# A change to a kernel

A Trainium2 kernel in raw Bass. Each change is traced through the code before it is run; then its result is given, and at the end why.

## The inputs

From the reference program:

~~~python
kernel_name = 'mk_conv_seq_d1_conv_nchw256_70c581'
~~~

The reference program's inputs, by name, type and shape:

~~~text
x: float32 [8, 256, 160, 160]
L0_conv_fusion_w: float32 [256, 1024]
L0_conv_fusion_b: float32 [256]
L0_conv_bn1_g: float32 [256]
L0_conv_bn1_b: float32 [256]
L0_conv_bn1_m: float32 [256]
L0_conv_bn1_v: float32 [256]
L0_conv_sa_w: float32 [1, 2, 7, 7]
L0_conv_ca_w1: float32 [16, 256]
L0_conv_ca_w2: float32 [256, 16]
L0_conv_proj_w: float32 [1024, 256]
L0_conv_proj_b: float32 [1024]
L0_conv_bn2_g: float32 [1024]
L0_conv_bn2_b: float32 [1024]
L0_conv_bn2_m: float32 [1024]
L0_conv_bn2_v: float32 [1024]
~~~

## The kernel

This version passes the check below.

~~~python
from contextlib import ExitStack
import concourse.bass as bass
from concourse import mybir
F32 = mybir.dt.float32
F32R = mybir.dt.float32r
BF16 = mybir.dt.bfloat16
ALU = mybir.AluOpType
ACT = mybir.ActivationFunctionType
AX = mybir.AxisListType
P = 128
EPS = 1e-5
ROWS = [5] * 16
EXTRA = 6
THIRD = 40
CPX = 800
class Slot:
    def __init__(self, k, tiles, lag, nt):
        self.k = k
        self.a = k < nt
        self.turn = 1 <= k <= nt
        self.c = lag <= k < nt + lag
        self.c_next = lag <= k + 1 < nt + lag
        self.load_next = k + 1 < nt
        self.load_second = k + 2 < nt
        self.b, self.t = divmod(k, tiles)
        self.u = k % 2
        self.kc = k - lag
        self.pc = self.kc % 2
        self.kn = self.kc + 1
        self.pn = self.kn % 2
        self.c_is_first = k == lag
        self.first_of_image = self.c and self.kc % tiles == 0
        self.next_is_first = self.c_next and self.kn % tiles == 0
        self.nb = self.b - 1
        self.phase = self.t if self.b >= 1 and self.t <= lag - tiles and self.nb < nt // tiles else None
def haar_block(nc, x, fusion_w, fusion_b, bn1_g, bn1_b, bn1_m, bn1_v, sa_w, ca_w1, ca_w2,
               proj_w, proj_b, bn2_g, bn2_b, bn2_m, bn2_v, out):
    B, C, H, W = x.shape
    H2, W2 = H // 2, W // 2
    CT = C // P
    TILES = len(ROWS)
    LAG = TILES + EXTRA
    NT = B * TILES
    RMAX = max(ROWS)
    PXM = RMAX * W2
    XPM = 4 * PXM
    NPX = H2 * W2
    RINGPX = 3 * THIRD * W2
    NCH = NPX // CPX
    HID = ca_w1.shape[0]
    OC = proj_w.shape[0]
    NB = OC // P
    KS = sa_w.shape[2]
    PAD = KS // 2
    HP = H2 + 2 * PAD
    NK = 2 * KS
    FIRST = [sum(ROWS[:t]) for t in range(TILES)]
    assert C == 2 * P and W2 == H2 <= P and sum(ROWS) == H2 == 2 * THIRD and PXM <= 512
    assert THIRD in FIRST and TILES % 2 == 0 and NPX % CPX == 0 and THIRD * W2 % CPX == 0 and NCH == 8
    x_v = x.rearrange("b (i p) h w -> b i p (h w)", p=P)
    out_v = out.rearrange("b (i p) h w -> b i p (h w)", p=P)
    sig_dram = nc.dram_tensor("sig_scratch", [1, NPX], F32, kind="Internal").ap()
    def px_of(k):
        return ROWS[k % TILES] * W2
    def ring_px(b, px, n):
        half, rest = divmod(px, THIRD * W2)
        at = (2 * b + half) % 3 * THIRD * W2 + rest
        return slice(at, at + n)
    def ring(k):
        b, t = divmod(k, TILES)
        return ring_px(b, FIRST[t] * W2, px_of(k))
    def dram(v, k, i):
        b, t = divmod(k, TILES)
        return v[b, i, :, 4 * FIRST[t] * W2:4 * (FIRST[t] + ROWS[t]) * W2]
    with ExitStack() as ctx:
        def sb(name, shape, dt=F32):
            return ctx.enter_context(nc.sbuf_tensor(name, shape, dt))
        def sem(name):
            return ctx.enter_context(nc.semaphore(name))
        fused = sb("fused", [P, CT, RINGPX])
        xin = sb("xin", [P, CT, XPM])
        x_hi = sb("x_hi", [P, CT, XPM], F32R)
        x_lo = sb("x_lo", [P, CT, XPM], F32R)
        xre = sb("xre", [P, 2, CT, XPM])
        wf_hi = sb("wf_hi", [P, CT, 4, C], F32R)
        wf_lo = sb("wf_lo", [P, CT, 4, C], F32R)
        wp_hi = sb("wp_hi", [P, CT, OC], F32R)
        wp_lo = sb("wp_lo", [P, CT, OC], F32R)
        y_hi = sb("y_hi", [P, 2, CT, PXM], F32R)
        y_lo = sb("y_lo", [P, 2, CT, PXM], F32R)
        relu = sb("relu", [P, 2, PXM])
        sd = sb("sd", [P, 2, 2 * PXM])
        cell = sb("cell", [P, XPM])
        mx = sb("mx", [P, 2, PXM])
        sm = sb("sm", [P, 2, PXM])
        sigb = sb("sigb", [P, 2, CPX])
        junk = sb("junk", [P, CPX], BF16)
        maps = sb("maps", [W2, 2, HP])
        band = sb("band", [W2, NK, W2])
        sig = sb("sig", [H2, W2])
        ident = sb("ident", [P, P])
        ones = sb("ones", [P, 2])
        eye_pad = sb("eye_pad", [W2, W2 + 2 * PAD])
        taps = sb("taps", [W2, NK * KS])
        mlp_w = sb("mlp_w", [P, 4, P])
        v1 = sb("v1", [P, 5, CT])
        v2 = sb("v2", [P, 5, NB])
        t1 = sb("t1", [P, 4, CT + NB])
        bias1 = t1[:, 3, 0:CT]
        bias2 = t1[:, 3, CT:CT + NB]
        nbias2 = sb("nbias2", [P, NB])
        both = sb("both", [P, 2, CT])
        part = sb("part", [P, 2, CT, NCH])
        pool = sb("pool", [P, CT, 2])
        hid = sb("hid", [P, 2])
        logit = sb("logit", [P, CT])
        ch = sb("ch", [P, CT])
        stage = xre[:, :, :, :].rearrange("p a b c -> p (a b c)")
        fw = stage[:, 0:CT * 4 * C].rearrange("p (t q c) -> p t q c", t=CT, q=4)
        fh = stage[:, 8 * C:8 * C + CT * 4 * C].rearrange("p (t q c) -> p t q c", t=CT, q=4)
        pw = stage[:, 16 * C:16 * C + NB * C].rearrange("p (t c) -> p t c", t=NB)
        tmp = cell[:, 0:4 * C].rearrange("p (q c) -> p q c", q=4)
        tmp2 = sigb[:, :, :].rearrange("p a b -> p (a b)")[:, 0:4 * C].rearrange("p (q c) -> p q c", q=4)
        m1 = mx[:, 0, 0:C]
        m2 = mx[:, 1, 0:CT * P].rearrange("p (t h) -> p t h", t=CT)
        pp = [ctx.enter_context(nc.psum_tensor(f"pp{j}", [P, 512], F32)) for j in range(4)]
        pf = [ctx.enter_context(nc.psum_tensor(f"pf{j}", [P, 512], F32)) for j in range(2)]
        pm = ctx.enter_context(nc.psum_tensor("pm", [P, 1024], F32))
        MEANS = 896
        w_landed = sem("w_landed")
        v_landed = sem("v_landed")
        mlp_landed = sem("mlp_landed")
        taps_landed = sem("taps_landed")
        m_zero = sem("m_zero")
        ident_ready = sem("ident_ready")
        pool_mem = sem("pool_mem")
        ones_ready = sem("ones_ready")
        var_ready = sem("var_ready")
        root_ready = sem("root_ready")
        dve_step = sem("dve_step")
        fh_ready = sem("fh_ready")
        pw_ready = sem("pw_ready")
        wf_psum = sem("wf_psum")
        wfhi_ready = sem("wfhi_ready")
        wflo_ready = sem("wflo_ready")
        wp_psum = sem("wp_psum")
        wphi_ready = sem("wphi_ready")
        wplo_ready = sem("wplo_ready")
        mlp_psum = sem("mlp_psum")
        mlp_ready = sem("mlp_ready")
        bias_ready = sem("bias_ready")
        band_pass = sem("band_pass")
        x_landed = [sem(f"x_landed{i}") for i in range(CT)]
        xhi_ready = [sem(f"xhi_ready{i}") for i in range(CT)]
        xlo_ready = [sem(f"xlo_ready{i}") for i in range(CT)]
        x_used0 = sem("x_used0")
        f_psum = sem("f_psum")
        f_ready = sem("f_ready")
        mx_ready = sem("mx_ready")
        sm_ready = sem("sm_ready")
        t_psum = sem("t_psum")
        map_ready = sem("map_ready")
        conv_psum = sem("conv_psum")
        sig_ready = sem("sig_ready")
        sig_stored = sem("sig_stored")
        sigb_landed = [sem(f"sigb_landed{p}") for p in range(2)]
        mult_done = sem("mult_done")
        csum_done = sem("csum_done")
        pool_ready = sem("pool_ready")
        hid_psum = sem("hid_psum")
        hid_ready = sem("hid_ready")
        logit_psum = sem("logit_psum")
        logit_ready = sem("logit_ready")
        ch_ready = sem("ch_ready")
        hi_ready = sem("hi_ready")
        lo_ready = sem("lo_ready")
        p_psum = sem("p_psum")
        r_ready = sem("r_ready")
        sd_ready = sem("sd_ready")
        cell_ready = sem("cell_ready")
        added_v = sem("added_v")
        added_p = sem("added_p")
        xre_landed = [[sem(f"xre_landed{p}{i}") for i in range(CT)] for p in range(2)]
        stored = [[sem(f"stored{p}{i}") for i in range(CT)] for p in range(2)]
        LL, LH, HL, HH = range(4)
        GATED = {1: (0, 1), 2: (2, 3), 3: (4, 5), 4: (6, 7)}
        LAST = LAG - TILES
        def need(eng, s, value):
            if value > 0:
                eng.wait_ge(s, value)
        slots = [Slot(k, TILES, LAG, NT) for k in range(NT + LAG)]
        def pairs(i, k):
            return xin[:, i, 0:4 * px_of(k)].rearrange("p (z w s) -> p s z w", w=W2, s=2)
        def halves(v, i, k):
            return v[:, i, 0:4 * px_of(k)].rearrange("p (s z w) -> p s z w", s=2, w=W2)
        def residual(eng, ops, kc, i, hand, added):
            g = 2 * kc + i
            n = 2 * px_of(kc)
            part_of = slice(hand * n, (hand + 1) * n)
            eng.wait_ge(xre_landed[kc % 2][i], 16 * (kc // 2 + 1))
            eng.wait_ge(cell_ready, 2 * (g + 1))
            x_part = xre[:, kc % 2, i, part_of]
            ops.tensor_tensor(x_part, x_part, cell[:, part_of], ALU.add).then_inc(added, 1)
        block = ctx.enter_context(nc.Block())
        @block.sync
        def _(sp):
            sp.dma_start(fw, fusion_w.rearrange("(t p) (q c) -> p t q c", p=P, q=4)).then_inc(w_landed, 16)
            with nc.allow_non_contiguous_dma(reason="per-channel vectors"):
                for i, v in enumerate((fusion_b, bn1_g, bn1_b, bn1_m, bn1_v)):
                    sp.dma_start(v1[:, i, :], v.rearrange("(t p) -> p t", p=P)).then_inc(v_landed, 16)
            for i in range(CT):
                sp.dma_start(xin[:, i, 0:4 * px_of(0)], dram(x_v, 0, i)).then_inc(x_landed[i], 16)
            with nc.allow_non_contiguous_dma(reason="per-channel vectors"):
                for i, v in enumerate((proj_b, bn2_g, bn2_b, bn2_m, bn2_v)):
                    sp.dma_start(v2[:, i, :], v.rearrange("(t p) -> p t", p=P)).then_inc(v_landed, 16)
            sp.dma_start(pw, proj_w.rearrange("(t p) c -> p t c", p=P)).then_inc(w_landed, 16)
            sp.wait_ge(m_zero, 2)
            sp.dma_start(m1[0:HID, :], ca_w1).then_inc(mlp_landed, 16)
            with nc.allow_non_contiguous_dma(reason="short rows"):
                sp.dma_start(m2[:, :, 0:HID], ca_w2.rearrange("(t p) h -> p t h", p=P)).then_inc(mlp_landed, 16)
            sp.dma_start(taps[:, :], sa_w.rearrange("o m y x -> o (m y x)").to_broadcast([W2, NK * KS])
                         ).then_inc(taps_landed, 16)
            def load_x(k, i):
                sp.wait_ge(xlo_ready[i], k)
                sp.dma_start(xin[:, i, 0:4 * px_of(k)], dram(x_v, k, i)).then_inc(x_landed[i], 16)
            def load_residual(kc, i):
                need(sp, stored[kc % 2][i], 16 * (kc // 2))
                sp.dma_start(xre[:, kc % 2, i, 0:4 * px_of(kc)], dram(x_v, kc, i)
                             ).then_inc(xre_landed[kc % 2][i], 16)
            def store(kc, i):
                sp.wait_ge(added_v, 2 * kc + i + 1)
                sp.wait_ge(added_p, 2 * kc + i + 1)
                sp.dma_start(dram(out_v, kc, i), xre[:, kc % 2, i, 0:4 * px_of(kc)]
                             ).then_inc(stored[kc % 2][i], 16)
            def load_sig(c):
                sp.dma_start(sigb[:, c % 2, :], sig_dram[:, c * CPX:(c + 1) * CPX].to_broadcast([P, CPX])
                             ).then_inc(sigb_landed[c % 2], 16)
            def reload(s, c):
                sp.wait_ge(mult_done, CT * (NCH * s.nb + c - 1))
                load_sig(c)
            def body(s):
                if s.phase == 1:
                    need(sp, mult_done, CT * NCH * s.nb)
                    sp.wait_ge(sig_ready, s.nb + 1)
                    sp.dma_start(sig_dram.rearrange("o (h w) -> (o h) w", w=W2), sig[:, :]
                                 ).then_inc(sig_stored, 16)
                    sp.wait_ge(sig_stored, 16 * (s.nb + 1))
                    load_sig(0)
                    load_sig(1)
                if s.load_second:
                    load_x(s.k + 2, 0)
                if s.c_next:
                    if s.kn == 0:
                        sp.wait_ge(wplo_ready, 4)
                        sp.wait_ge(wp_psum, 4)
                    load_residual(s.kn, 0)
                if s.phase in (2, 3, 4):
                    for c in GATED[s.phase]:
                        reload(s, c)
                if s.c and not s.c_is_first:
                    store(s.kc - 1, 1)
                if s.load_second:
                    load_x(s.k + 2, 1)
                if s.c_next:
                    load_residual(s.kn, 1)
                if s.c:
                    store(s.kc, 0)
            for i in range(CT):
                load_x(1, i)
            for s in slots:
                body(s)
            store(NT - 1, 1)
            for p in range(2):
                for i in range(CT):
                    sp.wait_ge(stored[p][i], 16 * (NT // 2))
        @block.gpsimd
        def _(gp):
            nc.gpsimd.memset(m1, 0.0).then_inc(m_zero, 1)
            nc.gpsimd.memset(mx[:, 1, 0:CT * P], 0.0).then_inc(m_zero, 1)
            nc.gpsimd.memset(ident[:, :], 0.0).then_inc(pool_mem, 1)
            nc.gpsimd.memset(eye_pad[:, :], 0.0).then_inc(pool_mem, 1)
            nc.gpsimd.memset(maps[:, :, :], 0.0).then_inc(ones_ready, 1)
            nc.gpsimd.memset(ones[:, :], 1.0).then_inc(ones_ready, 1)
            gp.wait_ge(pool_mem, 2)
            nc.gpsimd.affine_select(out=ident[:, :], in_=ident[:, :], compare_op=ALU.not_equal, fill=1.0,
                                    base=0, pattern=[[-1, P]], channel_multiplier=1).then_inc(ident_ready, 1)
            nc.gpsimd.affine_select(out=eye_pad[:, :], in_=eye_pad[:, :], compare_op=ALU.not_equal, fill=1.0,
                                    base=PAD, pattern=[[-1, W2 + 2 * PAD]], channel_multiplier=1
                                    ).then_inc(ident_ready, 1)
            def channel_sum(s):
                n = px_of(s.k)
                gp.wait_ge(f_ready, CT * (s.k + 1))
                gp.wait_ge(mx_ready, s.k + 1)
                need(gp, t_psum, s.k - 1)
                nc.gpsimd.tensor_tensor(sm[:, s.u, 0:n], fused[:, 0, ring(s.k)], fused[:, 1, ring(s.k)],
                                        ALU.add).then_inc(sm_ready, 1)
            def body(s):
                if s.c and not s.c_is_first:
                    if s.load_next:
                        gp.wait_ge(xlo_ready[0], s.k + 2)
                    residual(gp, nc.gpsimd, s.kc - 1, 1, 1, added_p)
                if s.a:
                    channel_sum(s)
                if s.c:
                    if s.load_next:
                        gp.wait_ge(xlo_ready[1], s.k + 2)
                    residual(gp, nc.gpsimd, s.kc, 0, 1, added_p)
            for s in slots:
                body(s)
            residual(gp, nc.gpsimd, NT - 1, 1, 1, added_p)
        @block.tensor
        def _(pe):
            pe.wait_ge(ident_ready, 1)
            pe.wait_ge(fh_ready, 8)
            for q in range(4):
                for i in range(CT):
                    for o in range(CT):
                        mm = pe.transpose(pp[q][:, (i * CT + o) * P:(i * CT + o + 1) * P],
                                          fh[:, o, q, i * P:(i + 1) * P], ident[:, :])
                mm.then_inc(wf_psum, 1)
            pe.wait_ge(pw_ready, 1)
            for q in range(4):
                bank = pf[q] if q < 2 else pm[:, (q - 2) * 512:(q - 1) * 512]
                for o in range(4):
                    mm = pe.transpose(bank[:, o * P:(o + 1) * P],
                                      pw[:, (q % 2) * 4 + o, (q // 2) * P:(q // 2 + 1) * P], ident[:, :])
                mm.then_inc(wp_psum, 1)
            pe.wait_ge(mlp_landed, 32)
            pe.wait_ge(wflo_ready, 1)
            for i in range(CT):
                pe.transpose(pp[0][:, i * P:(i + 1) * P], m1[:, i * P:(i + 1) * P], ident[:, :])
            for i in range(CT):
                mm = pe.transpose(pp[0][:, (CT + i) * P:(CT + i + 1) * P], m2[:, i, :], ident[:, :])
            mm.then_inc(mlp_psum, 1)
            pe.wait_ge(wflo_ready, 4)
            pe.wait_ge(wplo_ready, 4)
            pe.wait_ge(mlp_ready, 1)
            pe.wait_ge(ones_ready, 2)
            def project(s, i):
                g = 2 * s.kc + i
                n_px = px_of(s.kc)
                for n, j in enumerate((LH, LL, HH, HL)):
                    if j in (LH, HH):
                        need(pe, r_ready, 2 * g - 1 + n // 2)
                    else:
                        need(pe, sd_ready, 4 * g - 2 + n - 1)
                    cols = slice(j * C + i * P, j * C + (i + 1) * P)
                    for kt in range(CT):
                        for m, (w, y) in enumerate(((wp_hi, y_hi), (wp_lo, y_hi), (wp_hi, y_lo))):
                            mm = pe.matmul(pp[j][:, 0:n_px], w[:, kt, cols], y[:, s.pc, kt, 0:n_px],
                                           start=(kt == 0 and m == 0), stop=(kt == CT - 1 and m == 2))
                    mm.then_inc(p_psum, 1)
            def fusion(s, i):
                n_px = px_of(s.k)
                pe.wait_ge(xlo_ready[i], s.k + 1)
                xh, xl = (v[:, i, 0:4 * n_px].rearrange("p (s y e w) -> p s y e w", s=2, e=2, w=W2)
                          for v in (x_hi, x_lo))
                for q in range(4):
                    for o in range(CT):
                        if i == 0 and q == 0:
                            need(pe, f_ready, CT * (s.k - 1) + o + 1)
                        for m, (w, v) in enumerate(((wf_hi, xh), (wf_lo, xh), (wf_hi, xl))):
                            mm = pe.matmul(pf[o][:, 0:n_px].rearrange("p (y w) -> p y w", w=W2),
                                           w[:, i, q, o * P:(o + 1) * P], v[:, q % 2, :, q // 2, :],
                                           start=(i == 0 and q == 0 and m == 0),
                                           stop=(i == CT - 1 and q == 3 and m == 2))
                        if i == 0 and q == 3 and o == CT - 1:
                            mm.then_inc(x_used0, 1)
                        if i == CT - 1 and q == 3:
                            mm.then_inc(f_psum, 1)
            def turn(s):
                k = s.k - 1
                rows = ROWS[k % TILES]
                pe.wait_ge(mx_ready, k + 1)
                pe.wait_ge(sm_ready, k + 1)
                need(pe, map_ready, 2 * k)
                if s.phase == 1:
                    pe.wait_ge(sig_ready, s.nb + 1)
                if s.phase == LAST:
                    pe.wait_ge(logit_ready, s.nb + 1)
                for r in range(rows):
                    pe.transpose(pm[0:W2, r * P:(r + 1) * P], mx[:, k % 2, r * W2:(r + 1) * W2], ident[:, :])
                for r in range(rows):
                    mm = pe.matmul(pm[0:W2, MEANS + r:MEANS + r + 1], sm[:, k % 2, r * W2:(r + 1) * W2],
                                   ones[:, 0:1], start=True, stop=True)
                mm.then_inc(t_psum, 1)
            def body(s):
                if s.a:
                    fusion(s, 0)
                if s.phase == LAST:
                    pe.wait_ge(hid_ready, s.nb + 1)
                    for i in range(CT):
                        mm = pe.matmul(pm[:, 512 + 2 * i:514 + 2 * i], mlp_w[:, CT + i, :], hid[:, :],
                                       start=True, stop=True)
                    mm.then_inc(logit_psum, 1)
                    if s.a:
                        fusion(s, 1)
                    if s.turn:
                        turn(s)
                if s.c:
                    pe.wait_ge(lo_ready, CT * (s.kc + 1))
                    project(s, 0)
                if s.phase != LAST:
                    if s.turn:
                        turn(s)
                    if s.a:
                        fusion(s, 1)
                if s.c:
                    project(s, 1)
                if s.phase == 0:
                    pe.wait_ge(map_ready, 2 * s.k)
                    pe.wait_ge(band_pass, KS * NK)
                    for j in range(NK):
                        mm = pe.matmul(pm[0:H2, 0:W2], maps[:, j // KS, j % KS:j % KS + H2], band[:, j, :],
                                       start=(j == 0), stop=(j == NK - 1))
                    mm.then_inc(conv_psum, 1)
                if s.phase == LAST - 1:
                    pe.wait_ge(pool_ready, 2 * (s.nb + 1))
                    if s.turn:
                        pe.wait_ge(map_ready, 2 * s.k)
                    for i in range(CT):
                        mm = pe.matmul(pm[:, 0:2], mlp_w[:, i, :], pool[:, i, :],
                                       start=(i == 0), stop=(i == CT - 1))
                    mm.then_inc(hid_psum, 1)
            for s in slots:
                body(s)
        @block.scalar
        def _(act):
            def x_upper(k, i):
                act.wait_ge(x_landed[i], 16 * (k + 1))
                need(act, *((x_used0, k) if i == 0 else (f_psum, CT * k)))
                nc.scalar.activation(halves(x_hi, i, k), pairs(i, k), ACT.Copy).then_inc(xhi_ready[i], 1)
            act.wait_ge(var_ready, 2)
            nc.scalar.activation(t1[:, 1, :], t1[:, 0, :], ACT.Sqrt).then_inc(root_ready, 1)
            for q in range(4):
                act.wait_ge(wf_psum, q + 1)
                nc.scalar.activation(wf_hi[:, :, q, :], pp[q][:, :].rearrange("p (i o) -> p i o", i=CT),
                                     ACT.Copy).then_inc(wfhi_ready, 1)
            for i in range(CT):
                x_upper(0, i)
            for q in range(4):
                act.wait_ge(wp_psum, q + 1)
                bank = pf[q][:, :] if q < 2 else pm[:, (q - 2) * 512:(q - 1) * 512]
                nc.scalar.activation(wp_hi[:, q // 2, (q % 2) * 512:(q % 2 + 1) * 512], bank,
                                     ACT.Copy).then_inc(wphi_ready, 1)
            act.wait_ge(mlp_psum, 1)
            nc.scalar.activation(mlp_w[:, :, :].rearrange("p a b -> p (a b)"), pp[0][:, :],
                                 ACT.Copy).then_inc(mlp_ready, 1)
            act.wait_ge(bias_ready, 3)
            def relus(s, i):
                g = 2 * s.kc + i
                n_px = px_of(s.kc)
                for n, j in enumerate((LH, HH)):
                    act.wait_ge(p_psum, 4 * g + 1 + 2 * n)
                    need(act, sd_ready, 4 * g - 2 + 2 * n)
                    nc.scalar.activation(relu[:, n, 0:n_px], pp[j][:, 0:n_px], ACT.Relu,
                                         bias=bias2[:, j * CT + i:j * CT + i + 1]).then_inc(r_ready, 1)
            def chunk_means(s, c):
                act.wait_ge(mult_done, CT * (NCH * s.nb + c + 1))
                need(act, pool_ready, 2 * s.nb)
                for i in range(CT):
                    need(act, csum_done, CT * (NCH * s.nb + c) + i)
                    nc.scalar.activation(junk[:, :], fused[:, i, ring_px(s.nb, c * CPX, CPX)],
                                         ACT.Copy, scale=1.0 / NPX,
                                         accum_out=part[:, 0, i, c:c + 1]).then_inc(csum_done, 1)
            def upper(kc):
                n_px = px_of(kc)
                need(act, p_psum, 8 * (kc - 1))
                for i in range(CT):
                    nc.scalar.activation(y_hi[:, kc % 2, i, 0:n_px], fused[:, i, ring(kc)], ACT.Copy,
                                         scale=ch[:, i:i + 1]).then_inc(hi_ready, 1)
            def body(s):
                if s.phase == 1:
                    act.wait_ge(conv_psum, s.nb + 1)
                    need(act, sig_stored, 16 * s.nb)
                    nc.scalar.activation(sig[:, :], pm[0:H2, 0:W2], ACT.Sigmoid).then_inc(sig_ready, 1)
                if s.phase == LAST:
                    act.wait_ge(hid_psum, s.nb + 1)
                    nc.scalar.activation(hid[:, :], pm[:, 0:2], ACT.Relu).then_inc(hid_ready, 1)
                if s.load_next:
                    x_upper(s.k + 1, 0)
                if s.phase == LAST:
                    act.wait_ge(logit_ready, s.nb + 1)
                    nc.scalar.activation(ch[:, :], logit[:, :], ACT.Sigmoid).then_inc(ch_ready, 1)
                    act.wait_ge(ch_ready, s.nb + 1)
                    upper(s.kc)
                elif s.c:
                    relus(s, 0)
                if s.c_next and not s.next_is_first and s.phase != LAST:
                    upper(s.kn)
                for c in GATED.get(s.phase - 1, ()) if s.phase else ():
                    chunk_means(s, c)
                if s.a:
                    for o in range(CT):
                        act.wait_ge(f_psum, CT * s.k + o + 1)
                        nc.scalar.activation(fused[:, o, ring(s.k)], pf[o][:, 0:px_of(s.k)], ACT.Relu,
                                             bias=bias1[:, o:o + 1]).then_inc(f_ready, 1)
                if s.load_next:
                    x_upper(s.k + 1, 1)
                if s.phase == LAST:
                    relus(s, 0)
                    upper(s.kn)
                if s.c:
                    relus(s, 1)
            for s in slots:
                body(s)
        @block.vector
        def _(dve):
            steps = [0]
            def link(ins):
                steps[0] += 1
                ins.then_inc(dve_step, 1)
                dve.wait_ge(dve_step, steps[0])
            dve.wait_ge(v_landed, 160)
            nc.vector.tensor_scalar(t1[:, 0, 0:CT], v1[:, 4, :], EPS, None, ALU.add).then_inc(var_ready, 1)
            nc.vector.tensor_scalar(t1[:, 0, CT:], v2[:, 4, :], EPS, None, ALU.add).then_inc(var_ready, 1)
            dve.wait_ge(var_ready, 2)
            dve.wait_ge(root_ready, 1)
            link(nc.vector.reciprocal(t1[:, 2, :], t1[:, 1, :]))
            link(nc.vector.tensor_tensor(t1[:, 2, :], t1[:, 2, :], t1[:, 0, :], ALU.mult))
            link(nc.vector.scalar_tensor_tensor(t1[:, 1, :], t1[:, 1, :], 0.0, t1[:, 2, :], ALU.add, ALU.add))
            link(nc.vector.tensor_scalar(t1[:, 1, :], t1[:, 1, :], 0.5, None, ALU.mult))
            link(nc.vector.reciprocal(t1[:, 2, :], t1[:, 1, :]))
            for v, cols in ((v1, slice(0, CT)), (v2, slice(CT, CT + NB))):
                link(nc.vector.tensor_tensor(t1[:, 2, cols], t1[:, 2, cols], v[:, 1, :], ALU.mult))
                link(nc.vector.tensor_tensor(t1[:, 3, cols], v[:, 0, :], v[:, 3, :], ALU.subtract))
                link(nc.vector.tensor_tensor(t1[:, 3, cols], t1[:, 3, cols], t1[:, 2, cols], ALU.mult))
                link(nc.vector.tensor_tensor(t1[:, 3, cols], t1[:, 3, cols], v[:, 2, :], ALU.add))
            link(nc.vector.tensor_scalar(t1[:, 2, :], t1[:, 2, :], 0.5, None, ALU.mult))
            dve.wait_ge(w_landed, 16)
            for o in range(CT):
                w = tmp if o == 0 else tmp2
                link(nc.vector.tensor_scalar(w[:, :, :], fw[:, o, :, :], t1[:, 2, o:o + 1], None, ALU.mult))
                for j in range(2):
                    nc.vector.tensor_tensor(fw[:, o, 2 * j, :], w[:, 2 * j, :], w[:, 2 * j + 1, :], ALU.add)
                    ins = nc.vector.tensor_tensor(fw[:, o, 2 * j + 1, :], w[:, 2 * j, :], w[:, 2 * j + 1, :],
                                                  ALU.subtract)
                link(ins)
                for r in range(2):
                    nc.vector.tensor_tensor(fh[:, o, 2 * r, :], fw[:, o, r, :], fw[:, o, 2 + r, :], ALU.add
                                            ).then_inc(fh_ready, 1)
                    ins = nc.vector.tensor_tensor(fh[:, o, 2 * r + 1, :], fw[:, o, r, :], fw[:, o, 2 + r, :],
                                                  ALU.subtract)
                    ins.then_inc(fh_ready, 1)
            for q in range(4):
                dve.wait_ge(wfhi_ready, q + 1)
                nc.vector.tensor_tensor(wf_lo[:, :, q, :], pp[q][:, :].rearrange("p (i o) -> p i o", i=CT),
                                        wf_hi[:, :, q, :].bitcast(F32), ALU.subtract).then_inc(wflo_ready, 1)
            dve.wait_ge(w_landed, 32)
            for t in range(NB):
                ins = nc.vector.tensor_scalar(pw[:, t, :], pw[:, t, :], t1[:, 2, CT + t:CT + t + 1], None, ALU.mult)
            ins.then_inc(pw_ready, 1)
            link(nc.vector.tensor_scalar(bias2, bias2, 0.5, None, ALU.mult))
            nc.vector.tensor_scalar(nbias2[:, :], bias2, -1.0, None, ALU.mult).then_inc(bias_ready, 1)
            ll, hl = bias2[:, LL * CT:LL * CT + CT], bias2[:, HL * CT:HL * CT + CT]
            nc.vector.tensor_tensor(both[:, 0, :], ll, hl, ALU.add).then_inc(bias_ready, 1)
            nc.vector.tensor_tensor(both[:, 1, :], ll, hl, ALU.subtract).then_inc(bias_ready, 1)
            dve.wait_ge(bias_ready, 3)
            for q in range(4):
                dve.wait_ge(wphi_ready, q + 1)
                bank = pf[q][:, :] if q < 2 else pm[:, (q - 2) * 512:(q - 1) * 512]
                cols = slice((q % 2) * 512, (q % 2 + 1) * 512)
                nc.vector.tensor_tensor(wp_lo[:, q // 2, cols], bank, wp_hi[:, q // 2, cols].bitcast(F32),
                                        ALU.subtract).then_inc(wplo_ready, 1)
            def x_lower(k, i):
                dve.wait_ge(xhi_ready[i], k + 1)
                nc.vector.tensor_tensor(halves(x_lo, i, k), pairs(i, k), halves(x_hi, i, k).bitcast(F32),
                                        ALU.subtract).then_inc(xlo_ready[i], 1)
            for i in range(CT):
                x_lower(0, i)
            def bands(dx):
                for j in range(NK):
                    tap = taps[:, j * KS + dx:j * KS + dx + 1]
                    eye = eye_pad[:, dx:dx + W2]
                    if dx == 0:
                        ins = nc.vector.tensor_scalar(band[:, j, :], eye, tap, None, ALU.mult)
                    else:
                        if j == 0:
                            dve.wait_ge(band_pass, NK * dx)
                        ins = nc.vector.scalar_tensor_tensor(band[:, j, :], eye, tap, band[:, j, :],
                                                             ALU.mult, ALU.add)
                    ins.then_inc(band_pass, 1)
            def butterflies(s, i):
                g = 2 * s.kc + i
                n_px = px_of(s.kc)
                for n, j in enumerate((LL, HL)):
                    dve.wait_ge(p_psum, 4 * g + 2 + 2 * n)
                    dve.wait_ge(r_ready, 2 * g + 1 + n)
                    rows = sd[:, n, 0:2 * n_px].rearrange("p (y e w) -> p y e w", e=2, w=W2)
                    p = pp[j][:, 0:n_px].rearrange("p (y w) -> p y w", w=W2)
                    q = relu[:, n, 0:n_px].rearrange("p (y w) -> p y w", w=W2)
                    need(dve, cell_ready, 2 * g)
                    low = nbias2[:, j * CT + i:j * CT + i + 1]
                    nc.vector.scalar_tensor_tensor(rows[:, :, 0, :], p, low, q, ALU.max, ALU.add
                                                   ).then_inc(sd_ready, 1)
                    nc.vector.scalar_tensor_tensor(rows[:, :, 1, :], p, low, q, ALU.max, ALU.subtract
                                                   ).then_inc(sd_ready, 1)
            def cells(s, i):
                g = 2 * s.kc + i
                n_px = px_of(s.kc)
                dve.wait_ge(sd_ready, 4 * (g + 1))
                need(dve, added_v, g)
                need(dve, added_p, g)
                px = cell[:, 0:4 * n_px].rearrange("p (y w c) -> p y w c", w=W2, c=2)
                s0 = sd[:, 0, 0:2 * n_px].rearrange("p (y w) -> p y w", w=W2)
                s1 = sd[:, 1, 0:2 * n_px].rearrange("p (y w) -> p y w", w=W2)
                for c, op in enumerate((ALU.add, ALU.subtract)):
                    nc.vector.scalar_tensor_tensor(px[:, :, :, c], s0, both[:, c, i:i + 1], s1, ALU.add, op
                                                   ).then_inc(cell_ready, 1)
            def gate(s, c):
                dve.wait_ge(sigb_landed[c % 2], 16 * (NCH // 2 * s.nb + c // 2 + 1))
                if c == 0:
                    need(dve, pool_ready, 2 * s.nb)
                for i in range(CT):
                    f = fused[:, i, ring_px(s.nb, c * CPX, CPX)]
                    nc.vector.tensor_tensor_reduce(f, f, sigb[:, c % 2, :], 1.0, 0.0, ALU.mult, ALU.max,
                                                   part[:, 1, i, c:c + 1]).then_inc(mult_done, 1)
            def lower(kc):
                n_px = px_of(kc)
                for i in range(CT):
                    dve.wait_ge(hi_ready, CT * kc + i + 1)
                    nc.vector.scalar_tensor_tensor(y_lo[:, kc % 2, i, 0:n_px], fused[:, i, ring(kc)],
                                                   ch[:, i:i + 1], y_hi[:, kc % 2, i, 0:n_px].bitcast(F32),
                                                   ALU.mult, ALU.subtract).then_inc(lo_ready, 1)
            def channel_max(s):
                n_px = px_of(s.k)
                dve.wait_ge(f_ready, CT * (s.k + 1))
                need(dve, t_psum, s.k - 1)
                nc.vector.tensor_tensor(mx[:, s.u, 0:n_px], fused[:, 0, ring(s.k)], fused[:, 1, ring(s.k)],
                                        ALU.max).then_inc(mx_ready, 1)
            def spatial(s):
                t = (s.k - 1) % TILES
                rows = ROWS[t]
                at = slice(FIRST[t] + PAD, FIRST[t] + PAD + rows)
                dve.wait_ge(t_psum, s.k)
                nc.vector.tensor_reduce(maps[:, 1, at], pm[0:W2, 0:rows * P].rearrange("p (r c) -> p r c", r=rows),
                                        AX.X, ALU.max).then_inc(map_ready, 1)
                nc.vector.tensor_scalar(maps[:, 0, at], pm[0:W2, MEANS:MEANS + rows], 1.0 / C, None, ALU.mult
                                        ).then_inc(map_ready, 1)
            def body(s):
                ahead = s.phase == LAST
                if ahead:
                    if s.c and not s.c_is_first:
                        residual(dve, nc.vector, s.kc - 1, 1, 0, added_v)
                    dve.wait_ge(logit_psum, s.nb + 1)
                    nc.vector.tensor_reduce(logit[:, :], pm[:, 512:516].rearrange("p (i v) -> p i v", i=CT),
                                            AX.X, ALU.add).then_inc(logit_ready, 1)
                if s.load_next:
                    x_lower(s.k + 1, 0)
                if ahead:
                    lower(s.kc)
                if s.c and not ahead:
                    butterflies(s, 0)
                    if not s.c_is_first:
                        residual(dve, nc.vector, s.kc - 1, 1, 0, added_v)
                    cells(s, 0)
                if s.turn and not ahead:
                    spatial(s)
                if s.c_next and not s.next_is_first and not ahead:
                    lower(s.kn)
                if s.phase == LAST - 1:
                    dve.wait_ge(csum_done, CT * NCH * (s.nb + 1))
                    dve.wait_ge(mult_done, CT * NCH * (s.nb + 1))
                    nc.vector.tensor_reduce(pool[:, :, 0], part[:, 0, :, :], AX.X, ALU.add).then_inc(pool_ready, 1)
                    nc.vector.tensor_reduce(pool[:, :, 1], part[:, 1, :, :], AX.X, ALU.max).then_inc(pool_ready, 1)
                if s.a:
                    channel_max(s)
                if s.load_next:
                    x_lower(s.k + 1, 1)
                if ahead:
                    if s.turn:
                        spatial(s)
                    butterflies(s, 0)
                    cells(s, 0)
                    if s.c_next:
                        lower(s.kn)
                if s.c:
                    butterflies(s, 1)
                    residual(dve, nc.vector, s.kc, 0, 0, added_v)
                    cells(s, 1)
                if 1 <= s.k <= KS:
                    bands(s.k - 1)
                for c in GATED.get(s.phase, ()):
                    gate(s, c)
            dve.wait_ge(taps_landed, 16)
            dve.wait_ge(ident_ready, 2)
            for s in slots:
                body(s)
            residual(dve, nc.vector, NT - 1, 1, 0, added_v)
_INS = ["x"] + ["L0_conv_" + n for n in (
    "fusion_w", "fusion_b", "bn1_g", "bn1_b", "bn1_m", "bn1_v", "sa_w", "ca_w1", "ca_w2",
    "proj_w", "proj_b", "bn2_g", "bn2_b", "bn2_m", "bn2_v")]
def kernel(**inputs):
    import numpy as _np
    import concourse.bacc as _bacc
    from concourse import mybir as _mybir
    from concourse.bass_utils import run_bass_kernel_spmd as _run
    nc = _bacc.Bacc("TRN2", target_bir_lowering=False, num_devices=1, dynamic_dma_scratch_size=1024)
    arrays, args = {}, []
    for name in _INS:
        a = _np.ascontiguousarray(inputs[name])
        arrays[f"in_{name}_dram"] = a
        args.append(nc.dram_tensor(f"in_{name}_dram", a.shape, _mybir.dt.from_np(a.dtype), kind="ExternalInput").ap())
    shape = inputs["x"].shape
    args.append(nc.dram_tensor("out_0_dram", shape, _mybir.dt.float32, kind="ExternalOutput").ap())
    haar_block(nc, *args)
    r = _run(nc, [arrays], core_ids=[0])
    return r.results[0]["out_0_dram"]
~~~

## The check

Each version is built for the chip and then run in the instruction-level simulator with its race detector on. The run must end, and the outputs must be finite and agree with the reference within bounds. A version can fail by a data race, a semaphore race, a deadlock, NaN or inf, wrong values, a read of memory that it has not written, or a refusal by the build. The simulator fills memory that was never written with NaN and refuses most reads of bytes that still belong to an earlier tile.

## Change 1, to the kernel above

~~~diff
--- before.py
+++ after.py
@@ -79,11 +79,12 @@
             return ctx.enter_context(nc.semaphore(name))
         fused = sb("fused", [P, CT, RINGPX])
         xin = sb("xin", [P, CT, XPM])
-        x_hi = sb("x_hi", [P, CT, XPM], F32R)
-        x_lo = sb("x_lo", [P, CT, XPM], F32R)
+        x_hi = sb("x_hi", [P, XPM], F32R)
+        x_lo = sb("x_lo", [P, XPM], F32R)
         xre = sb("xre", [P, 2, CT, XPM])
-        wf_hi = sb("wf_hi", [P, CT, 4, C], F32R)
-        wf_lo = sb("wf_lo", [P, CT, 4, C], F32R)
+        wf_hi = sb("wf_hi", [P, 4, C], F32R)
+        wf_lo = sb("wf_lo", [P, 4, C], F32R)
+        wf = sb("wf", [P, 4, C])
         wp_hi = sb("wp_hi", [P, CT, OC], F32R)
         wp_lo = sb("wp_lo", [P, CT, OC], F32R)
         y_hi = sb("y_hi", [P, 2, CT, PXM], F32R)
@@ -151,8 +152,8 @@
         bias_ready = sem("bias_ready")
         band_pass = sem("band_pass")
         x_landed = [sem(f"x_landed{i}") for i in range(CT)]
-        xhi_ready = [sem(f"xhi_ready{i}") for i in range(CT)]
-        xlo_ready = [sem(f"xlo_ready{i}") for i in range(CT)]
+        xhi_ready = sem("xhi_ready")
+        xlo_ready = sem("xlo_ready")
         x_used0 = sem("x_used0")
         f_psum = sem("f_psum")
         f_ready = sem("f_ready")
@@ -189,10 +190,10 @@
             if value > 0:
                 eng.wait_ge(s, value)
         slots = [Slot(k, TILES, LAG, NT) for k in range(NT + LAG)]
-        def pairs(i, k):
-            return xin[:, i, 0:4 * px_of(k)].rearrange("p (z w s) -> p s z w", w=W2, s=2)
-        def halves(v, i, k):
-            return v[:, i, 0:4 * px_of(k)].rearrange("p (s z w) -> p s z w", s=2, w=W2)
+        def pairs(k):
+            return xin[:, 0, 0:4 * px_of(k)].rearrange("p (z w s) -> p s z w", w=W2, s=2)
+        def halves(v, k):
+            return v[:, 0:4 * px_of(k)].rearrange("p (s z w) -> p s z w", s=2, w=W2)
         def residual(eng, ops, kc, i, hand, added):
             g = 2 * kc + i
             n = 2 * px_of(kc)
@@ -221,7 +222,7 @@
             sp.dma_start(taps[:, :], sa_w.rearrange("o m y x -> o (m y x)").to_broadcast([W2, NK * KS])
                          ).then_inc(taps_landed, 16)
             def load_x(k, i):
-                sp.wait_ge(xlo_ready[i], k)
+                sp.wait_ge(*((xlo_ready, k) if i == 0 else (f_psum, CT * k)))
                 sp.dma_start(xin[:, i, 0:4 * px_of(k)], dram(x_v, k, i)).then_inc(x_landed[i], 16)
             def load_residual(kc, i):
                 need(sp, stored[kc % 2][i], 16 * (kc // 2))
@@ -259,14 +260,14 @@
                         reload(s, c)
                 if s.c and not s.c_is_first:
                     store(s.kc - 1, 1)
-                if s.load_second:
-                    load_x(s.k + 2, 1)
+                if s.load_next and s.k > 0:
+                    load_x(s.k + 1, 1)
                 if s.c_next:
                     load_residual(s.kn, 1)
                 if s.c:
                     store(s.kc, 0)
-            for i in range(CT):
-                load_x(1, i)
+            load_x(1, 0)
+            load_x(1, 1)
             for s in slots:
                 body(s)
             store(NT - 1, 1)
@@ -297,13 +298,13 @@
             def body(s):
                 if s.c and not s.c_is_first:
                     if s.load_next:
-                        gp.wait_ge(xlo_ready[0], s.k + 2)
+                        gp.wait_ge(xlo_ready, s.k + 2)
                     residual(gp, nc.gpsimd, s.kc - 1, 1, 1, added_p)
                 if s.a:
                     channel_sum(s)
                 if s.c:
-                    if s.load_next:
-                        gp.wait_ge(xlo_ready[1], s.k + 2)
+                    if s.c_next and not s.next_is_first:
+                        gp.wait_ge(lo_ready, CT * (s.kn + 1))
                     residual(gp, nc.gpsimd, s.kc, 0, 1, added_p)
             for s in slots:
                 body(s)
@@ -327,12 +328,14 @@
                 mm.then_inc(wp_psum, 1)
             pe.wait_ge(mlp_landed, 32)
             pe.wait_ge(wflo_ready, 1)
+            pe.wait_ge(wfhi_ready, 2)
             for i in range(CT):
                 pe.transpose(pp[0][:, i * P:(i + 1) * P], m1[:, i * P:(i + 1) * P], ident[:, :])
             for i in range(CT):
                 mm = pe.transpose(pp[0][:, (CT + i) * P:(CT + i + 1) * P], m2[:, i, :], ident[:, :])
             mm.then_inc(mlp_psum, 1)
             pe.wait_ge(wflo_ready, 4)
+            pe.wait_ge(wfhi_ready, 8)
             pe.wait_ge(wplo_ready, 4)
             pe.wait_ge(mlp_ready, 1)
             pe.wait_ge(ones_ready, 2)
@@ -350,23 +353,30 @@
                             mm = pe.matmul(pp[j][:, 0:n_px], w[:, kt, cols], y[:, s.pc, kt, 0:n_px],
                                            start=(kt == 0 and m == 0), stop=(kt == CT - 1 and m == 2))
                     mm.then_inc(p_psum, 1)
-            def fusion(s, i):
+            def fusion_split(s):
                 n_px = px_of(s.k)
-                pe.wait_ge(xlo_ready[i], s.k + 1)
-                xh, xl = (v[:, i, 0:4 * n_px].rearrange("p (s y e w) -> p s y e w", s=2, e=2, w=W2)
+                pe.wait_ge(xlo_ready, s.k + 1)
+                xh, xl = (v[:, 0:4 * n_px].rearrange("p (s y e w) -> p s y e w", s=2, e=2, w=W2)
                           for v in (x_hi, x_lo))
                 for q in range(4):
                     for o in range(CT):
-                        if i == 0 and q == 0:
+                        if q == 0:
                             need(pe, f_ready, CT * (s.k - 1) + o + 1)
                         for m, (w, v) in enumerate(((wf_hi, xh), (wf_lo, xh), (wf_hi, xl))):
                             mm = pe.matmul(pf[o][:, 0:n_px].rearrange("p (y w) -> p y w", w=W2),
-                                           w[:, i, q, o * P:(o + 1) * P], v[:, q % 2, :, q // 2, :],
-                                           start=(i == 0 and q == 0 and m == 0),
-                                           stop=(i == CT - 1 and q == 3 and m == 2))
-                        if i == 0 and q == 3 and o == CT - 1:
-                            mm.then_inc(x_used0, 1)
-                        if i == CT - 1 and q == 3:
+                                           w[:, q, o * P:(o + 1) * P], v[:, q % 2, :, q // 2, :],
+                                           start=(q == 0 and m == 0), stop=False)
+                mm.then_inc(x_used0, 1)
+            def fusion_plain(s):
+                n_px = px_of(s.k)
+                pe.wait_ge(x_landed[1], 16 * (s.k + 1))
+                v = xin[:, 1, 0:4 * n_px].rearrange("p (y e w s) -> p s y e w", s=2, e=2, w=W2)
+                for q in range(4):
+                    for o in range(CT):
+                        mm = pe.matmul(pf[o][:, 0:n_px].rearrange("p (y w) -> p y w", w=W2),
+                                       wf[:, q, o * P:(o + 1) * P], v[:, q % 2, :, q // 2, :],
+                                       start=False, stop=(q == 3))
+                        if q == 3:
                             mm.then_inc(f_psum, 1)
             def turn(s):
                 k = s.k - 1
@@ -386,7 +396,7 @@
                 mm.then_inc(t_psum, 1)
             def body(s):
                 if s.a:
-                    fusion(s, 0)
+                    fusion_split(s)
                 if s.phase == LAST:
                     pe.wait_ge(hid_ready, s.nb + 1)
                     for i in range(CT):
@@ -394,7 +404,7 @@
                                        start=True, stop=True)
                     mm.then_inc(logit_psum, 1)
                     if s.a:
-                        fusion(s, 1)
+                        fusion_plain(s)
                     if s.turn:
                         turn(s)
                 if s.c:
@@ -404,7 +414,7 @@
                     if s.turn:
                         turn(s)
                     if s.a:
-                        fusion(s, 1)
+                        fusion_plain(s)
                 if s.c:
                     project(s, 1)
                 if s.phase == 0:
@@ -426,18 +436,17 @@
                 body(s)
         @block.scalar
         def _(act):
-            def x_upper(k, i):
-                act.wait_ge(x_landed[i], 16 * (k + 1))
-                need(act, *((x_used0, k) if i == 0 else (f_psum, CT * k)))
-                nc.scalar.activation(halves(x_hi, i, k), pairs(i, k), ACT.Copy).then_inc(xhi_ready[i], 1)
+            def x_upper(k):
+                act.wait_ge(x_landed[0], 16 * (k + 1))
+                need(act, x_used0, k)
+                nc.scalar.activation(halves(x_hi, k), pairs(k), ACT.Copy).then_inc(xhi_ready, 1)
             act.wait_ge(var_ready, 2)
             nc.scalar.activation(t1[:, 1, :], t1[:, 0, :], ACT.Sqrt).then_inc(root_ready, 1)
             for q in range(4):
                 act.wait_ge(wf_psum, q + 1)
-                nc.scalar.activation(wf_hi[:, :, q, :], pp[q][:, :].rearrange("p (i o) -> p i o", i=CT),
-                                     ACT.Copy).then_inc(wfhi_ready, 1)
-            for i in range(CT):
-                x_upper(0, i)
+                nc.scalar.activation(wf_hi[:, q, :], pp[q][:, 0:C], ACT.Copy).then_inc(wfhi_ready, 1)
+                nc.scalar.activation(wf[:, q, :], pp[q][:, C:2 * C], ACT.Copy).then_inc(wfhi_ready, 1)
+            x_upper(0)
             for q in range(4):
                 act.wait_ge(wp_psum, q + 1)
                 bank = pf[q][:, :] if q < 2 else pm[:, (q - 2) * 512:(q - 1) * 512]
@@ -478,7 +487,7 @@
                     act.wait_ge(hid_psum, s.nb + 1)
                     nc.scalar.activation(hid[:, :], pm[:, 0:2], ACT.Relu).then_inc(hid_ready, 1)
                 if s.load_next:
-                    x_upper(s.k + 1, 0)
+                    x_upper(s.k + 1)
                 if s.phase == LAST:
                     act.wait_ge(logit_ready, s.nb + 1)
                     nc.scalar.activation(ch[:, :], logit[:, :], ACT.Sigmoid).then_inc(ch_ready, 1)
@@ -495,8 +504,6 @@
                         act.wait_ge(f_psum, CT * s.k + o + 1)
                         nc.scalar.activation(fused[:, o, ring(s.k)], pf[o][:, 0:px_of(s.k)], ACT.Relu,
                                              bias=bias1[:, o:o + 1]).then_inc(f_ready, 1)
-                if s.load_next:
-                    x_upper(s.k + 1, 1)
                 if s.phase == LAST:
                     relus(s, 0)
                     upper(s.kn)
@@ -543,9 +550,9 @@
                                                   ALU.subtract)
                     ins.then_inc(fh_ready, 1)
             for q in range(4):
-                dve.wait_ge(wfhi_ready, q + 1)
-                nc.vector.tensor_tensor(wf_lo[:, :, q, :], pp[q][:, :].rearrange("p (i o) -> p i o", i=CT),
-                                        wf_hi[:, :, q, :].bitcast(F32), ALU.subtract).then_inc(wflo_ready, 1)
+                dve.wait_ge(wfhi_ready, 2 * q + 1)
+                nc.vector.tensor_tensor(wf_lo[:, q, :], pp[q][:, 0:C], wf_hi[:, q, :].bitcast(F32),
+                                        ALU.subtract).then_inc(wflo_ready, 1)
             dve.wait_ge(w_landed, 32)
             for t in range(NB):
                 ins = nc.vector.tensor_scalar(pw[:, t, :], pw[:, t, :], t1[:, 2, CT + t:CT + t + 1], None, ALU.mult)
@@ -562,12 +569,11 @@
                 cols = slice((q % 2) * 512, (q % 2 + 1) * 512)
                 nc.vector.tensor_tensor(wp_lo[:, q // 2, cols], bank, wp_hi[:, q // 2, cols].bitcast(F32),
                                         ALU.subtract).then_inc(wplo_ready, 1)
-            def x_lower(k, i):
-                dve.wait_ge(xhi_ready[i], k + 1)
-                nc.vector.tensor_tensor(halves(x_lo, i, k), pairs(i, k), halves(x_hi, i, k).bitcast(F32),
-                                        ALU.subtract).then_inc(xlo_ready[i], 1)
-            for i in range(CT):
-                x_lower(0, i)
+            def x_lower(k):
+                dve.wait_ge(xhi_ready, k + 1)
+                nc.vector.tensor_tensor(halves(x_lo, k), pairs(k), halves(x_hi, k).bitcast(F32),
+                                        ALU.subtract).then_inc(xlo_ready, 1)
+            x_lower(0)
             def bands(dx):
                 for j in range(NK):
                     tap = taps[:, j * KS + dx:j * KS + dx + 1]
@@ -646,7 +652,7 @@
                     nc.vector.tensor_reduce(logit[:, :], pm[:, 512:516].rearrange("p (i v) -> p i v", i=CT),
                                             AX.X, ALU.add).then_inc(logit_ready, 1)
                 if s.load_next:
-                    x_lower(s.k + 1, 0)
+                    x_lower(s.k + 1)
                 if ahead:
                     lower(s.kc)
                 if s.c and not ahead:
@@ -665,8 +671,6 @@
                     nc.vector.tensor_reduce(pool[:, :, 1], part[:, 1, :, :], AX.X, ALU.max).then_inc(pool_ready, 1)
                 if s.a:
                     channel_max(s)
-                if s.load_next:
-                    x_lower(s.k + 1, 1)
                 if ahead:
                     if s.turn:
                         spatial(s)
~~~

### Trace

1. Hunks in order.
- `x_hi`, `x_lo` shrink to `[P, XPM]`; `wf_hi`, `wf_lo` to `[P, 4, C]`; new `wf [P, 4, C]` in F32.
- `xhi_ready` and `xlo_ready` become one semaphore each.
- `pairs` and `halves` use channel half 0 only.
- `load_x(k, 1)` now waits `f_psum >= 2k`. In the slot loop it loads tile k+1 instead of k+2, and slot 0 skips it.
- gpsimd: the second residual waits `lo_ready` in place of `xlo_ready[1]`.
- PE: added waits `wfhi_ready` 2 and 8; `fusion` becomes `fusion_split` plus `fusion_plain`.
- ACT: `wf_hi` and `wf` are evacuated separately, and `x_upper(k, 1)` goes.
- DVE: `wf_lo` waits `2*q + 1`, and `x_lower(k, 1)` goes.

2. Space: `x_hi` and `x_lo` each lose 1600*4 = 6400 bytes per partition, and `wf_hi` and `wf_lo` each lose 4096. `wf` adds 4096. SBUF use falls.

3. Weight layout. The transposes put block (i, o) of quarter q at `pp[q][:, (i*CT+o)*P ...]`. Half i=0 is columns 0:256 and i=1 is 256:512. `wf_hi[:, q, :]` copies 0:C and `wf[:, q, :]` copies C:2*C, with o at `o*P`. The matmul slices match.

4. Who writes `wf` before its first read? ACT increments `wfhi_ready` twice per q: value 2q+1 for `wf_hi`, 2q+2 for `wf`. PE's `pe.wait_ge(wfhi_ready, 8)` precedes every slot, so all four quarters of `wf` exist. `wf_lo` needs `wf_hi[:, q]`, finished at 2q+1; for q=3 that is 7. Values agree.

5. Reuse of `pp[0]` by the MLP transposes: its readers are DVE (`wflo_ready` 1) and now also the ACT copy into `wf` (`wfhi_ready` 2). Both are waited. `pp[1..3]` are next written in `project`, after 4 and 8.

6. Does the split evacuation put two engines on one PSUM bank? After `wfhi_ready` = 2q+1, DVE reads `pp[q][:, 0:C]` while ACT goes on to read `pp[q][:, C:2*C]`. Nothing orders those two reads; before the change, one ACT read covered the bank and DVE followed it. The Trainium skill's PSUM page says two engines reading the same bank and quadrant at once raise `PSUM_COLLISION`, reads included. The columns are disjoint and neither access writes, so the bytes are not a data race in the ordinary sense. Whether the check's detector counts a read against a read is not shown by the printed lines. This stays open as a real exposure.

7. Geometry of the plain half. Raw tile: 5 row pairs, e=2, w=80, s=2, which is 1600. `"p (y e w s) -> p s y e w"` indexed `[q % 2, :, q // 2, :]` gives [P, 5, 80] with w step 2. The split half reaches the same element: `pairs` moves s outward, with z = (y e). The moving size is 400 columns, one bank. F32 operands for both sides are already used in the convolution matmul, and `pf` receives F32.

8. Accumulation. `pf[0]` and `pf[1]` are separate banks. Split: `start` at q=0, m=0, then 11 more matmuls each. Plain: 4 more with `start=False`. Between the two come `project` (banks `pp`) and `turn` (bank `pm`), or the logits in `pm`; none touches `pf`. The old `f_ready` wait precedes the first write for each o.

9. `x_hi`/`x_lo` reuse. `x_upper(k)` waits `x_used0 >= k`, incremented on the last split matmul (q=3, o=1, m=2); the skill states that matmuls complete in program order. `x_lower(k)` waits `xhi_ready >= k+1`, so `x_lo` is also free.

10. `xin` reuse. Half 0: `load_x(k+2, 0)` waits `xlo_ready >= k+2`, meaning `x_lower(k+1)` finished; ACT's read precedes that through `xhi_ready`. Half 1: its only reader is `fusion_plain`. `load_x(k+1, 1)` waits `f_psum >= 2(k+1)`, the last plain matmul of tile k. Tile 0 is loaded in the prologue, tile 1 before the loop, tile 2 in slot 1, and tile NT-1 in slot NT-2. Each is loaded once, and `x_landed[1]` reaches 16(k+1) with one DMA in flight.

11. Does the pre-loop wait `f_psum >= 2` hang? SP has already issued the weights, vectors, tile 0, MLP and taps. PE's slot 0 needs `xlo_ready` 1 and `x_landed[1]` 16, and tile 0 has no `f_ready` or `turn`. It finishes, so SP proceeds.

12. Middle slots: `fusion_plain(k+1)` now needs SP's slot k. Earlier in that slot, SP waits for `store(kc-1, 1)`, the sigmoid work and the reloads. The store needs DVE after `project(s, 0)` of slot k, and gpsimd after `xlo_ready >= k+2`, which follows `fusion_split(k)`. At phase 2, reload c=2 waits `mult_done = 2*(8nb+1)` and c=3 two more, both from gates in the previous DVE slot. At phase 1, `sig_ready` follows the convolution at the end of PE's phase 0. None needs PE's slot k+1.

13. The LAST slot (phase 6) runs `fusion_plain` after `hid_ready`. ACT's hidden activation needs `hid_psum` from slot k-1 and comes before `x_upper(k+1)`. `x_upper(k+1)` needs `x_used0 = k+1`, issued first by PE. No cycle.

14. New gpsimd wait: `lo_ready >= 2(kn+1)` before residual (kc, 0). In an ordinary slot, `lower(kn)` follows `cells(s, 0)` and `spatial` on DVE and precedes `butterflies(s, 1)` and `cells(s, 1)`, the latter needing this `added_p`. In the LAST slot, `lower(kn)` also precedes `cells(s, 1)`. With `next_is_first` (phase 5) the wait is skipped, since `lower` for that tile comes in the next slot. At the end `c_next` is false. The removed `xlo_ready[1]` wait guarded no byte of `cell` or `xre`; those waits remain in `residual`.

15. Semaphores: `xlo_ready` has only DVE as incrementer, `xhi_ready` and `wfhi_ready` only ACT, and the `f_psum` increments come in PE order. No wait can be met by foreign increments.

16. Weighing: every write/read pair and count closes. The riskiest new access is the in-place read of `xin[:, 1]` against its refill, closed by `sp.wait_ge(*((xlo_ready, k) if i == 0 else (f_psum, CT * k)))`. The one open point is the pair of unordered reads of `pp[q]` by ACT and DVE. It would be a bank conflict if reads are counted; no bytes are written there. The forecast leans to a pass, with that conflict as the alternative.

Verdict before the run: it passes the check (chance of passing: 69 in 100).

### Result

The version failed with a data race.

~~~text
PsumBankConflict: PSUM bank conflict (core 0): DVE READ(pp0) and the earlier Activation READ(pp0) both use PSUM bank 0, partitions 0-31, and nothing orders them: the earlier instruction is Activation instruction #3 and engine DVE is only synchronized with Activation instructions through #2.
Prior Instruction I-17333 : ACT Activation out=[dt.float32@wf_set:[[1024, 128], [1, 256]]] in=[dt.float32@pp0_set+256:[[512, 128], [1, 256]], 0, 1, 0] func=ActivationFunctionType.Copy  update:S[wfhi_ready]++1
Current Instruction I-20662 : DVE TensorTensor wait:S[wfhi_ready]>=1 out=[dt.float32r@wf_lo_set:[[1024, 128], [1, 256]]] in=[dt.float32@pp0_set:[[512, 128], [1, 256]], dt.float32@wf_hi_set:[[1024, 128], [1, 256]]] op=AluOpType.subtract  update:S[wflo_ready]++1
~~~

## Trying a fix

Step 6 found it: DVE's `wf_lo` subtract reads `pp0` columns 0:256 after `wfhi_ready` >= 1, while Activation instruction #3 reads columns 256:512 into `wf`. DVE knows Activation only through #2. The patch must make DVE wait for both evacuations, count `2 * q + 2`.

~~~diff
--- before.py
+++ after.py
@@ -551,5 +551,5 @@
                     ins.then_inc(fh_ready, 1)
             for q in range(4):
-                dve.wait_ge(wfhi_ready, 2 * q + 1)
+                dve.wait_ge(wfhi_ready, 2 * q + 2)
                 nc.vector.tensor_tensor(wf_lo[:, q, :], pp[q][:, 0:C], wf_hi[:, q, :].bitcast(F32),
                                         ALU.subtract).then_inc(wflo_ready, 1)
~~~

ACT raises `wfhi_ready` twice per quarter, so counts 2, 4, 6 and 8 place each DVE read after both ACT reads of its bank. ACT waits only for `wf_psum` there, so no cycle arises, and count 8 is reachable. No space is added. The remaining risk is a fault hidden later: the `xin` refill order, the unsplit F32 matmuls joining an F32R accumulation, or the new `lo_ready` wait. Their counts close, so a pass is likely. Chance of passing: 87 in 100.

The patched version passed the check.

The run confirms the cause: with DVE waiting `2 * q + 2`, each read of `pp[q]` follows both ACT reads, and the whole of change 1 passes. The patched version was not run on a chip. This cures the conflict and adds only the order that the bank needs. It gives up any overlap of the `wf_lo` subtract with the `wf` copy of the same quarter.

## Why change 1 failed

The deciding rule is on the Trainium skill's PSUM page: two different engines may not access one bank × 32-partition quadrant at once, reads and disjoint columns included. Before the change, one ACT read covered each bank and DVE waited for it with `q + 1`.

A run on a chip can be harmed: the page reports `PSUM_COLLISION` and mostly wrong data from colliding reads. Whether these two reads overlap in time on a chip was not tested.

The trace in hindsight. Step 6 found the exact pair and the right rule, then left it open: "Whether the check's detector counts a read against a read is not shown by the printed lines." Step 16 turned that into a lean to a pass. The cited page had settled the hardware side, so "neither access writes" was no mitigation.

Step 4's "Values agree" holds for the data alone: of DVE's wait it asked only whether the `wf_hi` data was ready at 2q+1, not which accesses to `pp[q]` were still running. Step 5's wait `pe.wait_ge(wfhi_ready, 2)` orders PE, not DVE.

The patched version passed with the one wait changed, so the deadlock and accumulation arguments of steps 8 and 11 to 14 hold for this check.

To carry over. When one PSUM evacuation is split into two instructions on an engine, check that another engine's access to the same bank × quadrant is ordered before or after each of them, not just after the one whose data it uses; reads against reads count.
